# A change to a kernel

A Trainium2 kernel in raw Bass. Each change is traced through the code before it is run; then its result is given, and at the end why.

## The inputs

From the reference program:

~~~python
kernel_name = 'mk_perceiver_d1_seqx_r8_071ef0'
~~~

The reference program's inputs, by name, type and shape:

~~~text
x: float32 [16, 64, 256]
ctx_2048: float32 [16, 1601, 256]
mask_BxSxS2_ff0: float32 [16, 64, 1601]
L0_xattn_wq: float32 [256, 256]
L0_xattn_bq: float32 [256]
L0_xattn_wk: float32 [256, 256]
L0_xattn_bk: float32 [256]
L0_xattn_wv: float32 [256, 256]
L0_xattn_bv: float32 [256]
L0_xattn_wo: float32 [256, 256]
L0_xattn_bo: float32 [256]
L0_attn_W_Q: float32 [16, 256, 16]
L0_attn_W_K: float32 [16, 256, 16]
L0_attn_W_V: float32 [16, 256, 16]
L0_attn_W_G: float32 [256, 256]
L0_attn_W_O: float32 [256, 256]
L0_attn_gn_weight: float32 [256]
L0_attn_gn_bias: float32 [256]
L0_ffn_gate_w: float32 [16, 256]
L0_ffn_w_gate: float32 [16, 256, 176]
L0_ffn_w_up: float32 [16, 256, 176]
L0_ffn_w_down: float32 [16, 176, 256]
L0_ffn_sw_gate: float32 [256, 352]
L0_ffn_sw_up: float32 [256, 352]
L0_ffn_sw_down: float32 [352, 256]
~~~

## The kernel

This version passes the check below. Parts that the changes do not touch are left out, as marked.

~~~python
# ... lines 1 to 5 stand in the diff
F32 = mybir.dt.float32
BF16 = mybir.dt.bfloat16
F32R = mybir.dt.float32r
ACT = mybir.ActivationFunctionType
AX = mybir.AxisListType
P = 128
B, N, C = 16, 64, 256
L = 1601
H, D = 16, 16
KC = C // P
HH = H // KC
TILES = B * N // P
PAIRS = H // 2
# ... lines 19 to 22 left out
CO = [c * CT * P for c in range(NC4)]
# ... lines 24 to 26 left out
E, I, TOPK = 16, 176, 4
# ... lines 28 to 35 left out
def perceiver_program(nc, x, ctx_t, mask, wq, wk_t, wv_t, wo, bq, bo_b, bv_b, w_qkvg, w_o, gnw_t, gnb_t,
                      gate_t, w_gu, w_dn, ident, group_sel, fold_sel, cos_t, sin_t, decay, bk, out):
    with ExitStack() as ctx:
        def sem(name):
            return ctx.enter_context(nc.semaphore(name))
        def sb(stack, name, shape, dt=F32):
            return stack.enter_context(nc.sbuf_tensor(name, shape, dt))
        events = {}
        def ev(name):
            if name not in events:
                events[name] = sem(name)
            return events[name]
        def need(e, name, t):
            e.wait_ge(ev(name), t + 1)
        def hold(e):
            e.nop(nofuse=True)
        bank_s = [ctx.enter_context(nc.psum_tensor(f"scores{n}", [P, 512], F32)) for n in range(3)]
        bank_t = [ctx.enter_context(nc.psum_tensor(f"turned{n}", [P, 512], F32)) for n in range(2)]
        bank_x = ctx.enter_context(nc.psum_tensor("kv_proj", [P, 512], F32))
        bank_c = ctx.enter_context(nc.psum_tensor("chain", [P, 512], F32))
        bank_o = ctx.enter_context(nc.psum_tensor("attn_out", [P, 512], F32))
        ident_f = sb(ctx, "ident_f", [P, P])
        ident_b = sb(ctx, "ident_b", [P, P], BF16)
        o_all = sb(ctx, "o_all", [P, TILES, C])
        qt_all = sb(ctx, "qt_all", [P, KC, TILES * P])
        wo_qt = sb(ctx, "wo_qt", [P, KC, C], BF16)
        swo_b = sb(ctx, "swo_b", [P, C])
        fold = sb(ctx, "fold", [P, 2 * D])
        group = sb(ctx, "group", [P, 2])
        half_exp = sb(ctx, "power", [P, H])
        values0 = sb(ctx, "values0", [P, LT, C])
        mask0 = sb(ctx, "mask0", [P, L])
        wr = values0[:, 0:4 * KC, :].rearrange("p (k z) c -> p k (z c)", k=KC)
        dec = values0[:, 4 * KC:4 * KC + 4, :].rearrange("p z (h n) -> p (z h) n", n=N)
        wor = mask0[:, 0:KC * C].rearrange("p (k n) -> p k n", k=KC)
        gnw, gnb = mask0[:, 2 * C:2 * C + KC], mask0[:, 3 * C:3 * C + KC]
        gw = mask0[:, 4 * C:4 * C + KC * E].rearrange("p (k n) -> p k n", k=KC)
        cost = mask0[:, 5 * C:5 * C + 2 * D].rearrange("p (a d) -> p a d", a=2)
        sint = mask0[:, 5 * C + 2 * D:5 * C + 4 * D].rearrange("p (a d) -> p a d", a=2)
        s_ld = sem("chain_loaded")
        with ExitStack() as ph:
# ... lines 77 to 82 left out
            xs = sb(ph, "x_tile", [P, C])
            bo = sb(ph, "bo", [P, C])
            bv = sb(ph, "bv", [P, C])
            oi = sb(ph, "o_int", [P, C], BF16)
            oqt = sb(ph, "o_int_t", [P, KC, P], BF16)
            fs = sb(ph, "front_scales", [P, 4])
# ... lines 89 to 131 left out
            s_ttr = sem("scores_masked")
# ... lines 133 to 136 left out
            s_pv = sem("pv_done")
            s_oc = sem("attn_out_copied")
# ... lines 139 to 141 left out
            LASTI = TILES - 1
            SLOTS = 2 * PAIRS
# ... lines 144 to 198 left out
            def values(pe, n, bank):
                for h, lt in enumerate(range(2 * n, min(2 * n + 2, LT))):
                    rows = LAST if lt == LT - 1 else P
                    c = min(lt // CT, NC4 - 1)
                    at = lt * P - CO[c]
# ... lines 204 to 219 left out
            def keys_low(dve, n, count, bank):
# ... lines 221 to 224 left out
                dve.scalar_tensor_tensor(kl[:, m, cols], bank[:, 0:CM[c]], bks[:, m:m + 1],
                                         kh[:, m, cols].bitcast(F32), ALU.add, ALU.subtract).then_inc(s_klo, 1)
# ... lines 227 to 230 left out
            bank_4 = [bank_s[0], bank_s[1], bank_s[2], bank_o]
            bank_v = [bank_x, bank_c]
            s_bvo, s_xl, s_xb = sem("biases_loaded"), sem("x_tile_loaded"), sem("x_bias_added")
            s_fd, s_oi, s_oqt, s_y = sem("front_dve"), sem("o_int_ready"), sem("o_int_t_ready"), sem("y_copied")
            s_mv, s_fe, s_rs, s_xn, s_xnt = (sem("front_moments"), sem("front_var_eps"), sem("front_rstd_ready"), sem("xn2_ready"),
# ... lines 236 to 273 stand in the diff
                    dve.wait_ge(s_fd, 9 * t + k)
                    hold(dve)
                o = o_tile(t)
# ... lines 277 to 285 left out
                elif part == 1:
                    link(5, dve.tensor_scalar(o, o, fs[:, 2:3], 127.0, ALU.mult, ALU.min))
                    link(6, dve.tensor_scalar(o, o, -127.0, ROUND, ALU.max, ALU.add))
                    dve.tensor_scalar(oi[:, :], o, -ROUND, None, ALU.add).then_inc(s_oi, 1)
                elif part == 2:
                    dve.wait_ge(s_y, t + 1)
# ... lines 292 to 302 left out
            def front_pool(pool, t, part):
                if part == 0:
                    pool.wait_ge(s_xl, 16 * t + 16)
                    hold(pool)
                    pool.tensor_tensor(xs[:, :], xs[:, :], bo[:, :], ALU.add).then_inc(s_xb, 1)
                else:
                    pool.wait_ge(s_mv, t + 1)
                    hold(pool)
                    pool.tensor_scalar(frs[:, 0:1], fmv[:, 1:2], LN_EPS, None, ALU.add).then_inc(s_fe, 1)
                    pool.wait_ge(s_fe, t + 1)
                    hold(pool)
                    pool.tensor_tensor(frs[:, 1:2], frs[:, 0:1], half_exp[:, 0:1], ALU.pow).then_inc(s_rs, 1)
# ... lines 315 to 382 left out
            def _(sp):
# ... lines 384 to 405 left out
                def tile(i):
                    for s in range(2):
                        for c in range(NC4):
                            load(sp, 2 * i + 2 + s, c)
                        sp.wait_ge(s_ttr, 32 * (2 * i + s + 1))
# ... lines 411 to 418 left out
                for i in range(1, LASTI):
                    tile(i)
                    load_x(sp, i)
                sp.wait_ge(s_pv, SLOTS * LASTI + PAIRS)
                sp.wait_ge(s_ttr, 32 * (B - 1))
                for dst, src in ((wr, w_qkvg), (wor, w_o), (gw, gate_t)):
                    sp.dma_start(dst, src.rearrange("(k p) n -> p k n", p=P)).then_inc(s_ld, 16)
# ... lines 426 to 432 stand in the diff
                def heads_out(hs, s, m):
                    pool.wait_ge(s_oc, 4 * hs + 4)
                    after(pool, s_ot, hs)
                    hold(pool)
                    pool.tensor_tensor(om[:, :, :, :], oc[m][:, :, :, :],
                                       group[:, :].unsqueeze(1).unsqueeze(3).to_broadcast([P, 4, 2, N]),
                                       ALU.mult).then_inc(s_om, 1)
                    pool.wait_ge(s_om, hs + 1)
                    hold(pool)
                    pool.tensor_tensor(ot[s][:, 4 * m:4 * m + 4, :], om[:, :, 0, :], om[:, :, 1, :], ALU.add).then_inc(s_ot, 1)
                def tile(i, first, last):
                    for h in range(4):
# ... lines 445 to 448 left out
                        if h == 0 and not first:
                            front_pool(pool, i - 1, 0)
                        if h == 3 and not first:
                            front_pool(pool, i - 1, 1)
                        if h == 1 and i + 2 < TILES:
                            query_pool(pool, i + 2)
                        if not (first and h == 0):
                            heads_out(hs - 1, ((h - 1) // 2) % 2, 1 - m)
# ... lines 457 to 462 stand in the diff
                    pool.wait_ge(ev("consts_set"), 2)
                    query_pool(pool, 0)
# ... lines 465 to 485 left out
                for i in range(1, LASTI):
                    tile(i, False, False)
# ... lines 488 to 494 stand in the diff
                    hs, m, s = 4 * i + h, h % 2, (h // 2) % 2
                    if m == 0 and c == 0:
                        pe.wait_ge(s_qb, 2 * i + h // 2 + 1)
                    pe.wait_ge(s_klo, 4 * hs + c + 1 if hs > 1 else FIRST_KEYS.index(4 * hs + c) + 1)
                    cols = slice(CO[c], CO[c] + CM[c])
# ... lines 500 to 508 left out
                def turn(i, u, g):
# ... lines 510 to 529 left out
                    bank = turned_bank(n, u, g)
# ... lines 531 to 535 left out
                def pv(n, u, b, project):
# ... lines 537 to 555 left out
                    bank = bank_v[(u + 1) % 2]
# ... lines 557 to 565 left out
                def tokens(b, s, bank):
                    pe.wait_ge(s_ot, 2 * b + 2)
                    pe.wait_ge(s_exp, 8 * b + 8)
                    r = slice(s * N, (s + 1) * N)
                    for p in range(PAIRS):
                        pe.matmul(bank[r, 32 * p:32 * p + 32], ot[s][:, p, :], fold[:, :], start=True, stop=True)
                    for h in range(2):
                        mm = pe.matmul(bank[r, C + PAIRS * h:C + PAIRS * (h + 1)], ident_f[:, h * N:(h + 1) * N], sums[s][:, :],
                                       start=True, stop=True)
                    mm.then_inc(s_otk, 1)
                def tile(i, first, last):
                    for u in range(SLOTS):
# ... lines 578 to 584 left out
                        if project:
# ... lines 586 to 591 left out
                            if u == 9 and not first:
                                pe.wait_ge(s_oqt, i)
                            if u == 11 and not first:
                                pe.wait_ge(s_y, i)
                            if u == 15 and not first:
                                pe.wait_ge(s_xnt, i)
# ... lines 598 to 604 left out
                        if valued:
                            if first and u == 1:
                                pe.wait_ge(s_klo, 9)
                            after(pe, s_oc, n - 1)
                            values(pe, u % PAIRS - 1, bank_v[(u + 1) % 2])
                        hh, c = (h + 2, 0) if j == 3 else (h + 1, j + 1)
                        if n >= ENDS:
# ... lines 612 to 617 stand in the diff
                            turn(i, u, 2)
# ... lines 619 to 623 left out
                        if u % PAIRS == 4 and not (first and u == 4):
                            if valued:
                                pe.wait_ge(s_vo, VN * (b + 1) + u % PAIRS)
                            else:
                                pe.wait_ge(s_oc, n - 1)
# ... lines 629 to 634 left out
                        if u in (8, 10, 14):
                            step = {8: 0, 10: 1, 14: 2}[u]
# ... lines 637 to 705 left out
                for i in range(1, LASTI):
                    tile(i, False, False)
# ... lines 708 to 723 stand in the diff
                    ii, uu = (i, u) if u < SLOTS else (i + 1, u - SLOTS)
# ... lines 725 to 728 left out
                    act.activation(sm[m][j][:, :], sm[m][j][:, :], ACT.Exp, bias=nmin[:, m, j:j + 1], scale=-1.0,
                                   accum_out=sums[s][:, 4 * m + j:4 * m + j + 1]).then_inc(s_exp, 1)
                def turned_out(i, u, g):
# ... lines 732 to 736 left out
                    act.activation(pt[u % 2][0:rows, 4 * g:4 * g + k, :],
                                   turned_bank(n, u, g)[0:rows, 0:k * P].rearrange("p (t n) -> p t n", t=k), ACT.Copy).then_inc(s_ta, 1)
                def out_copied(n, u):
                    m, j = (u // 4) % 2, u % 4
                    act.wait_ge(s_pv, n + 1)
                    act.activation(oc[m][:, j, :, :].rearrange("p h n -> p (h n)"), bank_v[(u + 1) % 2][:, 0:P],
                                   ACT.Copy).then_inc(s_oc, 1)
                def tile(i, first, last):
                    for u in range(SLOTS):
# ... lines 746 to 749 left out
                        valued = u % PAIRS > 0 and not (last and u >= PAIRS)
                        if not (first and u < 2):
                            uo = (u - 2) % SLOTS
# ... lines 753 to 755 left out
                        early = j != 3 and not (last and u + 1 >= SLOTS)
# ... lines 757 to 762 stand in the diff
                        if late:
                            exp(i, u + 1)
                        if valued:
                            values_out(act, 1 - u // PAIRS, u % PAIRS - 1, VN * (b + 1) + u % PAIRS, bank_v[(u + 1) % 2])
# ... lines 767 to 769 left out
                        if first and u in (2, 4, 6):
                            query_act(act, 1, u // 2 - 1, bank_v[(u + 1) % 2], C)
                        if u in (8, 10, 14):
                            step = {8: 0, 10: 1, 14: 2}[u]
                            if not first:
# ... lines 775 to 780 stand in the diff
                        act.activation(cx[c][:, 0], raw[c % 2][:, :, 0:CM[c]], ACT.Copy).then_inc(s_hi, 1)
                    def weights_high(m, name):
                        act.wait_ge(ev(name), 16)
                        act.activation(w_kv[:, m, 0], w_raw[:, m], ACT.Copy).then_inc(s_whi, 1)
# ... lines 785 to 817 left out
                for i in range(1, LASTI):
                    tile(i, False, False)
# ... lines 820 to 829 stand in the diff
                    hs, m, s = 4 * i + h, h % 2, (h // 2) % 2
# ... lines 831 to 833 left out
                    for j in range(4):
# ... lines 835 to 838 left out
                        dve.tensor_tensor_reduce(
                            out=sm[m][j][:, CO[c]:CO[c] + CH[c]], in0=bank_4[j][:, 0:CH[c]],
                            in1=mk[s][:, CO[c]:CO[c] + CH[c]], scale=-1.0, scalar=BIG, op0=ALU.add, op1=ALU.min,
                            accum_out=nmax[:, m, j, c:c + 1]).then_inc(s_ttr, 1)
                    if c == NC4 - 1:
                        dve.wait_ge(s_ttr, 16 * hs + 16)
# ... lines 845 to 853 left out
                def tokens_out(b, t, s, bank):
# ... lines 855 to 859 left out
                    dve.tensor_tensor(o_all[r, bass.ds(t, 1), :].rearrange("p t (a h d) -> p (t a) h d", a=PAIRS, d=D),
                                      bank[r, 0:C].rearrange("p (a h d) -> p a h d", a=PAIRS, d=D),
                                      rtok[r, :, :].rearrange("p h a -> p a h").unsqueeze(3)
                                      .to_broadcast([N, PAIRS, 2, D]), ALU.mult).then_inc(s_tok, 1)
                def tile(i, first, last):
                    for u in range(SLOTS):
# ... lines 866 to 877 left out
                        if not (last and hh > 3):
                            masked(i, hh, c)
                        if u % PAIRS == 4 and not (first and u == 4):
                            b = 2 * i + u // PAIRS - 1
# ... lines 882 to 887 stand in the diff
                            query_dve(dve, i + 2, {1: 0, 5: 1, 6: 2}[u])
                def start():
# ... lines 890 to 895 left out
                    def quantized(m, name):
# ... lines 897 to 906 left out
                        dve.tensor_scalar(w_i[:, m], w_in[:, m], -ROUND, None, ALU.add).then_inc(ev("w_int_ready"), 1)
# ... lines 908 to 927 left out
                    for a in range(KC):
                        dve.tensor_scalar(diag[:, a], ident_f[:, :], w_s[:, KC + a:KC + a + 1], None,
                                          ALU.mult).then_inc(ev("diag_ready"), 1)
# ... lines 931 to 934 left out
                    dve.tensor_copy(swo_b[:, :], bank_o[:, 0:C]).then_inc(ev("w_copied"), 1)
# ... lines 936 to 947 left out
                for i in range(1, LASTI):
# ... lines 949 to 967 stand in the diff
    comb_d = nc.dram_tensor("combine_rows", [E, TILES * P], F32)
# ... lines 969 to 980 left out
    s_wl = [sem(f"expert_w{n}") for n in range(2)]
    s_cs, s_cl = sem("combine_stored"), [sem(f"combine_loaded{n}") for n in range(2)]
    s_guh, s_gu, s_dh, s_dp = sem("wgu_high"), sem("wgu_split"), sem("wdn_high"), sem("wdn_split")
    s_ud, s_dn = sem("up_mm"), sem("down_done")
    def load_weights(sp, j, b):
        if not (isinstance(j, int) and j < 2):
            sp.wait_ge(s_dp, j - 1)
        sp.dma_start(wgu[b][:, :, :, :], w_gu[j]).then_inc(s_wl[b], 16)
        sp.dma_start(wdn[b][:, :], w_dn[j]).then_inc(s_wl[b], 16)
    def split_weights(pool, j, b, r):
        later = not (isinstance(j, int) and j < 2)
        pool.wait_ge(s_wl[b], 32 * (r + 1))
        if later:
            pool.wait_ge(s_ud, 3 if isinstance(j, int) else 2 * (j - 1))
        hold(pool)
        pool.tensor_copy(wgu_p[b][:, 0], wgu[b][:, :, :, :]).then_inc(s_guh, 1)
        pool.wait_ge(s_guh, j + 1)
        pool.tensor_tensor(wgu_p[b][:, 1], wgu[b][:, :, :, :], wgu_p[b][:, 0].bitcast(F32), ALU.subtract).then_inc(s_gu, 1)
        if later:
            pool.wait_ge(s_dn, 3 if isinstance(j, int) else 2 * (j - 1))
            hold(pool)
        pool.tensor_copy(wdn_p[b][:, 0], wdn[b][:, :]).then_inc(s_dh, 1)
        pool.wait_ge(s_dh, j + 1)
        pool.tensor_tensor(wdn_p[b][:, 1], wdn[b][:, :], wdn_p[b][:, 0].bitcast(F32), ALU.subtract).then_inc(s_dp, 1)
    tiles = range(TILES)
    STEPS = TILES + 7
    def lane_sb(name, shape, dt=F32, n=TILES):
        return [sb(ph, f"{name}{t}", shape, dt) for t in range(n)]
    def flat(ap):
        return ap.rearrange("p h d -> p (h d)")
# ... lines 1011 to 1014 left out
    xnt = [qt_all[:, :, t * P:(t + 1) * P] for t in tiles]
    yc = lane_sb("retained", [P, H, D])
    rv = lane_sb("ret_v", [P, C])
    ra = lane_sb("rotated", [P, 2 * H, D])
    rb = lane_sb("rot_sin", [P, 2 * H, D], n=2)
    ysq = [r[:, 0:H, :] for r in ra]
    xn = [flat(r[:, H:2 * H, :]) for r in ra]
    rqb = lane_sb("ret_q_blocks", [P, KC, 2, 2, N])
    rkt = lane_sb("ret_k_t", [P, KC, P])
# ... lines 1024 to 1026 left out
    gt = lane_sb("gate_t", [P, KC, 2 * P], n=TILES // 2)
# ... lines 1028 to 1030 left out
    gst = lane_sb("gn_stats", [P, 4, H])
    bank_a, bank_z, bank_v = bank_t, bank_x, bank_c
    bank_j = [bank_s[0], bank_s[1], bank_s[2], bank_o]
    bank_h = [bank_z] * 3 + [bank_a[0], bank_a[0], bank_j[1], bank_z, bank_z]
    sg = [sb(ph, f"silu{n}", [P, 512]) for n in range(2)]
    su = [sb(ph, f"gated{n}", [P, 512]) for n in range(2)]
# ... lines 1037 to 1042 stand in the diff
    s_yo, s_out = sem("y_added"), sem("out_stored")
    s_rt = sem("route_dve")
    NS = 2 * ST
# ... lines 1046 to 1057 stand in the diff
    def sync(sp):
        def load_combine(j, b):
            lo, hi = (j - ST) * P, (j - ST + 1) * P
            if j >= ST + 2:
                sp.wait_ge(s_aw, NB * (j - 1 - ST))
            cut = (hi - 1) // I * I - lo
            cut = cut if cut > 0 else P // 2
            for r0, r1 in ((0, cut), (cut, P)):
                e = (lo + r0) // I
                sp.dma_start(wc[b][r0:r1, :], comb_d[e:e + 1, :].to_broadcast([r1 - r0, TILES * P])).then_inc(s_cl[b], 16)
        for j in range(4):
            load_weights(sp, j, j % 2)
        sp.wait_ge(ev("combine_ready"), 2)
        sp.dma_start(comb_d[:, :], comb[:, :]).then_inc(s_cs, 16)
        sp.wait_ge(s_cs, 16)
        load_combine(3, 1)
        for j in range(4, JT):
            load_weights(sp, j, j % 2)
            load_combine(j, j % 2)
        for q in range(4):
            sp.wait_ge(s_yo, q + 1)
# ... lines 1079 to 1122 stand in the diff
                pe.wait_ge(ev("ret_ready"), 2 * (t - 1))
            if t >= 5:
                need(pe, "res_done", t - 5)
            for z in range(2):
                for hh in range(KC):
                    for s in range(2):
                        for j in range(4):
                            r, o = slice(32 * j, 32 * j + 32), (2 * z + hh) * P
                            mm = pe.matmul(bank_j[j][s * N:(s + 1) * N, o:o + P],
                                           rkt[t - 1 + z][r, hh, s * N:(s + 1) * N],
                                           rqb[t - 1 + z][r, hh, s].rearrange("p b n -> p (b n)"), start=True, stop=True)
                            if (z, hh, s) == (1, KC - 1, 1):
                                mm.then_inc(ev("sc_done"), 1)
        def ret_values(t):
            pe.wait_ge(ev("ret_ready"), 4 * (t // 2) + 4)
# ... lines 1138 to 1149 left out
        def head_turned(t):
# ... lines 1151 to 1153 left out
            elif t == 5:
                pe.wait_ge(ev("ret_ready"), 2 * TILES)
# ... lines 1156 to 1162 left out
        def out_proj(t):
            need(pe, "ht_ready", t)
            pe.wait_ge(ev("ret_ready"), 4 * min((t + 3) // 2, TILES // 2 - 1) + 2)
            if t:
                need(pe, "res_done", t - 1)
            for k in range(KC):
                mm = pe.matmul(bank_j[2][:, 0:C], ht[t][:, k, :], wor[:, k, :], start=(k == 0), stop=(k == KC - 1))
# ... lines 1170 to 1176 stand in the diff
            for k in range(KC):
                mm = pe.transpose(bank_v[:, k * P:(k + 1) * P], xn[t][:, k * P:(k + 1) * P], ident_f[:, :])
            mm.then_inc(ev("xn3_turned"), 1)
        def logits(t):
            if t == 3:
                pe.wait_ge(ev("ret_ready"), 2 * TILES)
            for a in range(4) if t == 3 else range(t, t + (t > 3)):
                need(pe, "x3s_ready", a)
                for k in range(KC):
# ... lines 1186 to 1192 stand in the diff
            for g, (bank, free, done) in enumerate(((bank_g, s_sg, s_gd), (bank_u, s_su, s_ud))):
                if not (isinstance(jn, int) and jn == 0):
                    pe.wait_ge(free, jn)
                for k, (a, x3, w) in enumerate((a, x3, w) for a in range(KC) for x3, w in ((x3h, 0), (x3h, 1), (x3l, 0))):
                    mm = pe.matmul(bank[:, :], wgu_p[b][:, w, g, a, :], x3[:, a, cols], start=(k == 0), stop=(k == 3 * KC - 1))
                mm.then_inc(done, 1)
        def down(jn, j, b, n, p, first, end=False):
# ... lines 1200 to 1202 left out
            for q in range(4):
                tt = 4 * n + q
# ... lines 1205 to 1219 left out
        def early_up(t):
# ... lines 1221 to 1223 left out
        def early_down(t):
# ... lines 1225 to 1227 left out
        def body(j, b, r):
            for n in range(NB):
                jn = NB * j + n
                up(jn, j, b, n)
                if n == 1:
# ... lines 1233 to 1240 stand in the diff
                for n in range(NB):
                    for a in range(4):
                        mm = pe.transpose(bank_w[n][0:E, a * P:(a + 1) * P], cw[:, 4 * n + a, :], ident_f[:, :])
                    mm.then_inc(ev("cw_turned"), 1)
            shared_up(q)
            if q > EARLY:
                shared_down(q - 1)
# ... lines 1248 to 1265 stand in the diff
            if t >= 4:
                need(dve, "yr_done", t - 4)
            for j in js:
                dve.wait_ge(ev("sc_done"), 2 * (t - 1) + j + 1)
                dve.tensor_tensor(ret[t // 2 % 2][:, j], bank_j[j][:, :].rearrange("p (z a n) -> p z a n", z=2, a=KC),
                                  dec.rearrange("p (a j b) n -> p j a (b n)", a=KC, j=4)[:, j].unsqueeze(1)
                                  .to_broadcast([P, 2, KC, 2 * N]), ALU.mult).then_inc(ev("ret_ready"), 1)
        def decay_first(t):
            pair_decay(t, (0, 2) if t < TILES - 1 else (0, 2, 1, 3))
# ... lines 1275 to 1277 left out
        def head_sums(t):
            need(dve, "yr_done", t)
            dve.tensor_reduce(gst[t][:, 0, :], heads(bank_z[:, 0:C]), AX.X, ALU.add).then_inc(ev("head_sum"), 1)
        def centred(t):
            need(dve, "head_sum", t)
            dve.scalar_tensor_tensor(yc[t][:, :, :], by_head(gst[t][:, 0, :]), -1.0 / D, heads(bank_z[:, 0:C]),
                                     ALU.mult, ALU.add).then_inc(ev("yc_done"), 1)
        def square_sums(t):
            need(dve, "ysq_ready", t)
            dve.tensor_reduce(gst[t][:, 3, :], ysq[t][:, :, :], AX.X, ALU.add).then_inc(ev("gn_sum"), 1)
        def head_normed(t):
# ... lines 1289 to 1294 left out
        def residual(t):
            need(dve, "wo_done", t)
            dve.tensor_tensor(o_all[:, t, :], o_all[:, t, :], bank_j[2][:, 0:C], ALU.add).then_inc(ev("res_done"), 1)
        def moments(t):
# ... lines 1299 to 1336 left out
        def route():
            logits = bank_o[:, 0:TILES * E].rearrange("p (t e) -> p t e", e=E)
# ... lines 1339 to 1353 left out
            link(dve.tensor_tensor(cw[:, :, :], ps[:, :, :], cw[:, :, :], ALU.subtract))
        def weigh():
# ... lines 1356 to 1363 stand in the diff
                for n in range(NB):
                    dve.wait_ge(ev("cw_turned"), n + 1)
# ... lines 1366 to 1374 left out
        for q in range(4):
            if q == 2:
                dve.wait_ge(ev("third_bank_done"), 1)
            if q == 3:
# ... lines 1379 to 1399 stand in the diff
        def head_out(t):
            need(act, "h_turned", t)
            for k in range(KC):
                ins = act.activation(ht[t][:, k, :], bank_h[t][:, k * P:(k + 1) * P], ACT.Identity, bias=gnb[:, k:k + 1],
                                     scale=gnw[:, k:k + 1])
            ins.then_inc(ev("ht_affine"), 1)
        def normed_out(t):
            need(act, "xn3_turned", t)
            act.activation(flat(x3s[t][:, :, :]), bank_v[:, 0:C], ACT.Copy).then_inc(ev("x3s_ready"), 1)
            need(act, "x3s_ready", t)
            act.activation(x3h[:, :, t * P:(t + 1) * P], x3s[t][:, :, :], ACT.Copy).then_inc(ev("x3h_ready"), 1)
        def silu(jn, p):
# ... lines 1412 to 1414 left out
            act.activation(sg[p][:, :], bank_g[:, :], ACT.Silu).then_inc(s_sg, 1)
        def high(jn, p, weighed):
# ... lines 1417 to 1422 left out
            act.activation(ah[p][:, :], su[p][:, :], ACT.Copy).then_inc(s_ah, 1)
# ... lines 1424 to 1426 left out
        def early_high(t):
            if t < EARLY:
                high(t, t % 2, False)
        def body(j, b, r):
# ... lines 1431 to 1437 stand in the diff
        for q in range(EARLY, len(SEQ)):
            silu(q, q % 2)
            high(q, q % 2, False)
        expert_loop(act, body)
    def gpsimd(pool, front):
        def head_roots(t):
            need(pool, "gn_sum", t)
            hold(pool)
            pool.tensor_scalar(gst[t][:, 1, :], gst[t][:, 3, :], 1.0 / D, GN_EPS, ALU.mult, ALU.add).then_inc(ev("gn_eps"), 1)
            need(pool, "gn_eps", t)
            pool.tensor_tensor(gst[t][:, 2, :], gst[t][:, 1, :], half_exp[:, :], ALU.pow).then_inc(ev("gn_root"), 1)
        def row_root(t):
            need(pool, "ln3", t)
            hold(pool)
            pool.tensor_scalar(rstd[t][:, 0:1], mv[t][:, 1:2], LN_EPS, None, ALU.add).then_inc(ev("ln3_eps"), 1)
            need(pool, "ln3_eps", t)
            hold(pool)
            pool.tensor_tensor(rstd[t][:, 1:2], rstd[t][:, 0:1], half_exp[:, 0:1], ALU.pow).then_inc(ev("ln3_root"), 1)
        def low_part(t):
            need(pool, "x3h_ready", t)
            pool.tensor_tensor(x3l[:, :, t * P:(t + 1) * P], x3s[t][:, :, :], x3h[:, :, t * P:(t + 1) * P].bitcast(F32),
# ... lines 1459 to 1471 stand in the diff
    f = np.float32
    ident = np.eye(P, dtype=f)
    fold = (p[:, None] % (2 * D) == np.arange(2 * D)[None]).astype(f)
    group = (p[:, None] // D % 2 == np.arange(2)[None]).astype(f)
    pos = (p % N).astype(f)
    hd = D // 2
    xscale = (np.arange(0, D, 2, dtype=f) + f(0.4 * D)) / f(1.4 * D)
    scale = xscale[None, :] ** (pos[:, None] / f(64))
# ... lines 1480 to 1530 left out
~~~

## The check

Each version is built for the chip and then run in the instruction-level simulator with its race detector on. The run must end, and the outputs must be finite and agree with the reference within bounds. A version can fail by a data race, a semaphore race, a deadlock, NaN or inf, wrong values, a read of memory that it has not written, or a refusal by the build. The simulator fills memory that was never written with NaN and refuses most reads of bytes that still belong to an earlier tile.

## Change 1, to the kernel above

~~~diff
--- before.py
+++ after.py
@@ -1,5 +1,6 @@
 from collections import namedtuple
 from contextlib import ExitStack
+from functools import partial
 import concourse.bass as bass
 from concourse import mybir
 from concourse.alu_op_type import AluOpType as ALU
@@ -236,38 +237,38 @@
                                              sem("xn2_t_ready"))
             s_ft = sem("front_mm")
             bulk.close()
-            rest = retention_and_experts(nc, ph, sb, sem, ev, need, hold, bank_s, bank_t, bank_x, bank_c, bank_o, ident_f,
-                                         o_all, group, half_exp, qt_all, wr, wor, gw, gnw, gnb, cost, sint, dec, s_ld, s_xnt,
-                                         w_gu, w_dn, out)
             def o_tile(t):
                 return o_all[:, bass.ds(t, 1), :].rearrange("p t c -> p (t c)")
-            def front_pe(pe, t, step, bank):
+            def front_pe(pe, t, step, bank, at=0):
                 if step == 0:
                     pe.wait_ge(s_oi, t + 1)
                     hold(pe)
                     for k in range(KC):
-                        mm = pe.transpose(bank[:, :].bitcast(BF16)[:, k * P:(k + 1) * P], oi[:, k * P:(k + 1) * P], ident_b[:, :])
+                        mm = pe.transpose(bank[:, :].bitcast(BF16)[:, 2 * at + k * P:2 * at + (k + 1) * P], oi[:, k * P:(k + 1) * P], ident_b[:, :])
                 elif step == 1:
                     pe.wait_ge(s_oqt, t + 1)
                     for k in range(KC):
-                        mm = pe.matmul(bank[:, 0:C], oqt[:, k, :], wo_qt[:, k, :], start=(k == 0), stop=(k == KC - 1))
+                        mm = pe.matmul(bank[:, at:at + C], oqt[:, k, :], wo_qt[:, k, :], start=(k == 0), stop=(k == KC - 1))
                 else:
                     pe.wait_ge(s_xn, t + 1)
                     for k in range(KC):
-                        mm = pe.transpose(bank[:, k * P:(k + 1) * P], xs[:, k * P:(k + 1) * P], ident_f[:, :])
+                        mm = pe.transpose(bank[:, at + k * P:at + (k + 1) * P], xs[:, k * P:(k + 1) * P], ident_f[:, :])
                 mm.then_inc(s_ft, 1)
-            def front_act(act, t, step, bank):
+            def front_act(act, t, step, bank, at=0):
                 act.wait_ge(s_ft, 3 * t + step + 1)
                 if step == 0:
-                    act.activation(oqt[:, :, :].rearrange("p k n -> p (k n)"), bank[:, :].bitcast(BF16)[:, 0:C], ACT.Copy).then_inc(s_oqt, 1)
+                    act.activation(oqt[:, :, :].rearrange("p k n -> p (k n)"), bank[:, :].bitcast(BF16)[:, 2 * at:2 * at + C], ACT.Copy).then_inc(s_oqt, 1)
                 elif step == 1:
                     hold(act)
-                    act.activation(o_tile(t), bank[:, 0:C], ACT.Identity, scale=fs[:, 1:2]).then_inc(s_y, 1)
+                    act.activation(o_tile(t), bank[:, at:at + C], ACT.Identity, scale=fs[:, 1:2]).then_inc(s_y, 1)
                 else:
                     act.wait_ge(s_qb, 2 * t + 2)
                     hold(act)
-                    act.activation(qt_all[:, :, bass.ds(t * P, P)], bank[:, 0:C].rearrange("p (k n) -> p k n", k=KC),
+                    act.activation(qt_all[:, :, bass.ds(t * P, P)], bank[:, at:at + C].rearrange("p (k n) -> p k n", k=KC),
                                    ACT.Copy).then_inc(s_xnt, 1)
+            rest = retention_and_experts(nc, ph, sb, sem, ev, need, hold, bank_s, bank_t, bank_x, bank_c, bank_o, ident_f,
+                                         o_all, group, half_exp, qt_all, wr, wor, gw, gnw, gnb, cost, sint, dec, s_ld, s_xnt, s_y, s_ttr, front_pe, front_act,
+                                         w_gu, w_dn, out)
             def front_dve(dve, t, part):
                 def link(k, ins):
                     ins.then_inc(s_fd, 1)
@@ -426,7 +427,7 @@
                 for dst, src in ((gnw, gnw_t), (gnb, gnb_t), (cost, cos_t), (sint, sin_t), (dec, decay)):
                     sp.dma_start(dst, src).then_inc(s_ld, 16)
                 load_x(sp, LASTI)
-                sp.wait_ge(s_pv, SLOTS * TILES)
+                sp.wait_ge(s_ttr, 32 * B)
                 rest.sync(sp)
             @blk.gpsimd
             def _(pool):
@@ -457,6 +458,8 @@
                         if m == 1 and not last:
                             for c in range(NC4):
                                 split(pool, b + 2, c)
+                        if last and h == 3:
+                            rest.gpsimd_early(pool)
                 def start():
                     pool.memset(half_exp[:, :], -0.5).then_inc(ev("consts_set"), 1)
                     pool.memset(ones[:, :], 1.0).then_inc(ev("consts_set"), 1)
@@ -488,7 +491,7 @@
                 tile(LASTI, False, True)
                 heads_out(4 * LASTI + 3, 1, 1)
                 front_pool(pool, LASTI, 0)
-                rest.gpsimd(pool, lambda: front_pool(pool, LASTI, 1))
+                rest.gpsimd(pool, lambda t: front_pool(pool, LASTI, 1) if t == 4 else None)
             @blk.tensor
             def _(pe):
                 def scores(i, h, c):
@@ -612,6 +615,8 @@
                             turn(i, u, 2)
                             if hh < 4:
                                 scores(i, hh, c)
+                            if u >= 12:
+                                rest.tensor_early(pe, u)
                             turn(i, u, 3)
                         elif u % PAIRS == 0:
                             scores(i, hh, c)
@@ -708,16 +713,10 @@
                 tile(LASTI, False, True)
                 pv(SLOTS * TILES - 1, SLOTS - 1, B - 1, False)
                 pe.wait_ge(s_oc, SLOTS * TILES - 1)
-                def last_front(step):
-                    if step == 0:
-                        pe.wait_ge(s_oc, SLOTS * TILES)
-                        tokens(B - 1, 1, bank_x)
-                    elif step < 3:
-                        front_pe(pe, LASTI, step - 1, bank_x)
-                    elif step == 3:
-                        pe.wait_ge(ev("ret_ready"), 4)
-                        front_pe(pe, LASTI, 2, bank_o)
-                rest.tensor(pe, last_front)
+                def last_tokens():
+                    pe.wait_ge(s_oc, SLOTS * TILES)
+                    tokens(B - 1, 1, bank_x)
+                rest.tensor(pe, last_tokens)
             @blk.scalar
             def _(act):
                 def exp(i, u):
@@ -757,6 +756,8 @@
                         late = j == 3 and not (last and u + 1 >= SLOTS)
                         if early:
                             exp(i, u + 1)
+                        if last and u == SLOTS - 1:
+                            rest.rotated_out(act, 0)
                         turned_out(i, u, 0 if n < ENDS else 2)
                         if project:
                             keys_high(act, 4 * (h % 2) + j, 9 + n, bank_v[u % 2])
@@ -775,6 +776,8 @@
                                 front_act(act, i - 1, step, bank_v[(u + 1) % 2])
                             if i + 2 < TILES:
                                 query_act(act, i + 2, step, bank_v[(u + 1) % 2], C)
+                        if last and u >= 14:
+                            rest.scalar_early(act, u)
                 def start():
                     def context_high(c):
                         act.wait_ge(s_raw[c % 2], 16 * (c // 2 + 1))
@@ -820,10 +823,8 @@
                 tile(LASTI, False, True)
                 for n in (SLOTS * TILES - 2, SLOTS * TILES - 1):
                     out_copied(n, n % SLOTS)
-                def last_front(step):
-                    if 0 < step < 4:
-                        front_act(act, LASTI, step - 1, bank_o if step == 3 else bank_x)
-                rest.scalar(act, last_front)
+                rest.gate_out(act, 0)
+                rest.scalar(act)
             @blk.vector
             def _(dve):
                 def masked(i, h, c):
@@ -882,6 +883,8 @@
                             tokens_out(b, i if u > PAIRS else i - 1, 1 - u // PAIRS, bank_v[(u + 1) % 2])
                         if u in (4, 5, 11, 13) and not first:
                             front_dve(dve, i - 1, {4: 0, 5: 1, 11: 2, 13: 3}[u])
+                        if last and u >= 12:
+                            rest.vector_early(dve, u)
                         if first and u < 2:
                             query_dve(dve, 1, u + 1)
                         if u in (1, 5, 6) and i + 2 < TILES:
@@ -949,19 +952,20 @@
                     tile(i, False, False)
                 tile(LASTI, False, True)
                 def last_front(step):
-                    if step == 0:
+                    if step == 2:
                         tokens_out(B - 1, LASTI, 1, bank_x)
                         front_dve(dve, LASTI, 0)
+                    elif step == 3:
                         front_dve(dve, LASTI, 1)
-                    elif step == 2:
+                    elif step == 4:
                         front_dve(dve, LASTI, 2)
-                    elif step == 3:
+                    elif step == 5:
                         front_dve(dve, LASTI, 3)
                 rest.vector(dve, last_front)
-Rest = namedtuple("Rest", "sync gpsimd tensor scalar vector")
+Rest = namedtuple("Rest", "sync gpsimd tensor scalar vector gpsimd_early tensor_early scalar_early vector_early rotated_out gate_out")
 def retention_and_experts(nc, ph, sb, sem, ev, need, hold, bank_s, bank_t, bank_x, bank_c, bank_o, ident_f,
-                          o_all, group, half_exp, qt_all, wr, wor, gw, gnw, gnb, cost, sint, dec, s_ld, s_xnt,
-                          w_gu, w_dn, out):
+                          o_all, group, half_exp, qt_all, wr, wor, gw, gnw, gnb, cost, sint, dec, s_ld, s_xnt, s_y, s_ttr,
+                          front_mm, front_copy, w_gu, w_dn, out):
     x3h = sb(ph, "x3_high", [P, KC, TILES * P], F32R)
     x3l = sb(ph, "x3_low", [P, KC, TILES * P], F32R)
     comb = sb(ph, "comb", [E, TILES * P])
@@ -1037,6 +1041,10 @@
     ah = [sb(ph, f"acts_high{n}", [P, 512], F32R) for n in range(2)]
     al = [sb(ph, f"acts_low{n}", [P, 512], F32R) for n in range(2)]
     bank_y = bank_j
+    bank_r = [bank_s[0], bank_s[1]] + [bank_a[t % 2] for t in range(2, TILES)]
+    bank_rv = [bank_s[2][:, 0:C], bank_o[:, 0:C]] + [bank_v[:, 0:C]] * (TILES - 2)
+    bank_gate = [bank_s[2]] + [bank_j[0]] * (TILES // 2 - 1)
+    FRONT_AT = {3: 0, 4: 1, 6: 2}
     bank_g, bank_u, bank_w = bank_t[0], bank_t[1], (bank_x, bank_c)
     s_gd = sem("gate_mm")
     s_sg, s_su, s_aw, s_ah, s_al = (sem(n) for n in ("silu_done", "gated_done", "acts_done", "acts_high_done", "acts_low_done"))
@@ -1046,12 +1054,97 @@
     NB = TILES * P // 512
     SEQ = [(0, 0), (1, 0), (0, 1), (1, 1), (2, 0), (2, 1)]
     EARLY = 2
+    def queries_keys(pe, t):
+        if t >= 4:
+            need(pe, "rk_ready", t - 2)
+        if t == TILES - 1:
+            pe.wait_ge(s_xnt, TILES)
+        for k in range(KC):
+            mm = pe.matmul(bank_r[t][:, :], xnt[t][:, k, :], wr[:, k, 0:2 * C], start=(k == 0), stop=(k == KC - 1))
+        mm.then_inc(ev("qk_done"), 1)
+    def rotated_turned(pe, t):
+        need(pe, "qk_rot", t)
+        rot = flat(ra[t][:, :, :])
+        for c in range(2 * KC):
+            mm = pe.transpose(bank_r[t][:, c * P:(c + 1) * P], rot[:, c * P:(c + 1) * P], ident_f[:, :])
+        mm.then_inc(ev("qk_turned"), 1)
+    def ret_v_proj(pe, t):
+        if t >= 7:
+            need(pe, "x3s_ready", t - 7)
+        elif t > 2:
+            need(pe, "rv_ready", t - 1)
+        if t == 5:
+            pe.wait_ge(s_y, TILES)
+        if t in FRONT_AT:
+            front_mm(pe, TILES - 1, FRONT_AT[t], bank_v, C)
+        for k in range(KC):
+            mm = pe.matmul(bank_rv[t], xnt[t][:, k, :], wr[:, k, 2 * C:3 * C], start=(k == 0), stop=(k == KC - 1))
+        mm.then_inc(ev("v_done"), 1)
+    def pair_gate(pe, t):
+        if t % 2:
+            return
+        if t:
+            pe.wait_ge(ev("ret_ready"), 2 * t - 3)
+        for m in range(KC):
+            for k in range(KC):
+                mm = pe.matmul(bank_gate[t // 2][:, 2 * m * P:2 * (m + 1) * P], wr[:, k, 3 * C + m * P:3 * C + (m + 1) * P],
+                               qt_all[:, k, t * P:(t + 2) * P], start=(k == 0), stop=(k == KC - 1))
+        mm.then_inc(ev("gate_done"), 1)
+    def rotate(dve, t):
+        need(dve, "qk_done", t)
+        qk = bank_r[t][:, :].rearrange("p (a h d) -> p a h d", a=2, d=D)
+        dve.tensor_tensor(ra[t][:, :, :].rearrange("p (a h) d -> p a h d", a=2), qk,
+                          cost[:, :, :].unsqueeze(2).to_broadcast([P, 2, H, D]), ALU.mult)
+        for z in range(2):
+            zs, zo = slice(8 * z, 8 * z + 8), slice(8 - 8 * z, 16 - 8 * z)
+            tt = dve.tensor_tensor(rb[t % 2][:, :, zs].rearrange("p (a h) d -> p a h d", a=2), qk[:, :, :, zo],
+                                   sint[:, :, zs].unsqueeze(2).to_broadcast([P, 2, H, D // 2]), ALU.mult)
+        tt.then_inc(ev("rot_terms"), 1)
+        need(dve, "rot_terms", t)
+        dve.tensor_tensor(ra[t][:, :, :], ra[t][:, :, :], rb[t % 2][:, :, :], ALU.add).then_inc(ev("qk_rot"), 1)
+    def rotated_out(act, t):
+        need(act, "qk_turned", t)
+        for b in range(2):
+            act.activation(rqb[t][:, :, :, b, :], bank_r[t][:, 0:C].rearrange("p (k s n) -> p k s n", k=KC, s=2),
+                           ACT.Identity, scale=group[:, b:b + 1])
+        act.activation(flat(rkt[t][:, :, :]), bank_r[t][:, C:2 * C], ACT.Copy).then_inc(ev("rk_ready"), 1)
+    def ret_v_out(act, t):
+        need(act, "v_done", t)
+        act.activation(rv[t][:, :], bank_rv[t], ACT.Copy).then_inc(ev("rv_ready"), 1)
+        if t in FRONT_AT:
+            front_copy(act, TILES - 1, FRONT_AT[t], bank_v, C)
+    def gate_out(act, t):
+        if t % 2:
+            return
+        need(act, "gate_done", t // 2)
+        act.activation(flat(gt[t // 2][:, :, :]), bank_gate[t // 2][:, :], ACT.Silu).then_inc(ev("gate_ready"), 1)
+    def tensor_early(pe, u):
+        if u == 12:
+            pe.wait_ge(s_ld, 16 * 8)
+            pe.wait_ge(s_ttr, 32 * B)
+        if u in (12, 13):
+            queries_keys(pe, u - 12)
+            ret_v_proj(pe, u - 12)
+        else:
+            rotated_turned(pe, u - 14)
+        if u == 14:
+            need(pe, "rv_ready", 0)
+            pair_gate(pe, 0)
+    def vector_early(dve, u):
+        if u in (12, 13):
+            rotate(dve, u - 12)
+    def scalar_early(act, u):
+        if u == 14:
+            ret_v_out(act, 0)
+            ret_v_out(act, 1)
+        elif u == 15:
+            rotated_out(act, 1)
     def expert_loop(e, body):
         with e.Fori(1, (JT - 1) // 2) as r:
             body(2 * r + 1, 1, r)
             body(2 * r + 2, 0, r + 1)
     def steps(*parts):
-        for step in range(STEPS):
+        for step in range(3, STEPS):
             for behind, part in parts:
                 if 0 <= step - behind < TILES:
                     part(step - behind)
@@ -1079,44 +1172,15 @@
             sp.dma_start(out.rearrange("(t p) c -> p t c", p=P)[:, 2 * q:2 * q + 2, :],
                          o_all[:, 2 * q:2 * q + 2, :]).then_inc(s_out, 16)
         sp.wait_ge(s_out, 64)
+    def gpsimd_early(pool):
+        for j in range(2):
+            split_weights(pool, j, j, 0)
     def tensor(pe, front):
-        def queries_keys(t):
-            if t >= 2:
-                need(pe, "rk_ready", t - 2)
-            if t == TILES - 1:
-                pe.wait_ge(s_xnt, TILES)
-            for k in range(KC):
-                mm = pe.matmul(bank_a[t % 2][:, :], xnt[t][:, k, :], wr[:, k, 0:2 * C], start=(k == 0), stop=(k == KC - 1))
-            mm.then_inc(ev("qk_done"), 1)
-        def rotated_turned(t):
-            need(pe, "qk_rot", t)
-            rot = flat(ra[t][:, :, :])
-            for c in range(2 * KC):
-                mm = pe.transpose(bank_a[t % 2][:, c * P:(c + 1) * P], rot[:, c * P:(c + 1) * P], ident_f[:, :])
-            mm.then_inc(ev("qk_turned"), 1)
-        def ret_v_proj(t):
-            if t >= 7:
-                need(pe, "x3s_ready", t - 7)
-            elif t:
-                need(pe, "rv_ready", t - 1)
-            for k in range(KC):
-                mm = pe.matmul(bank_v[:, 0:C], xnt[t][:, k, :], wr[:, k, 2 * C:3 * C], start=(k == 0), stop=(k == KC - 1))
-            mm.then_inc(ev("v_done"), 1)
-        def pair_gate(t):
-            if t % 2:
-                return
-            if t:
-                pe.wait_ge(ev("ret_ready"), 2 * t - 3)
-            for m in range(KC):
-                for k in range(KC):
-                    mm = pe.matmul(bank_j[0][:, 2 * m * P:2 * (m + 1) * P], wr[:, k, 3 * C + m * P:3 * C + (m + 1) * P],
-                                   qt_all[:, k, t * P:(t + 2) * P], start=(k == 0), stop=(k == KC - 1))
-            mm.then_inc(ev("gate_done"), 1)
         def pair_scores(t):
             if t % 2 == 0:
                 return
-            if t == 3:
-                pe.wait_ge(s_xnt, TILES)
+            if t == 1:
+                need(pe, "rv_ready", 1)
             need(pe, "rk_ready", t)
             need(pe, "gate_ready", t // 2)
             if t > 1:
@@ -1170,7 +1234,10 @@
             mm.then_inc(ev("wo_done"), 1)
         def normed_turned(t):
             need(pe, "xn3_ready", t)
-            if t + 6 < TILES:
+            if t == 0:
+                pe.wait_ge(s_xnt, TILES)
+                need(pe, "rv_ready", 6)
+            elif t + 6 < TILES:
                 need(pe, "rv_ready", t + 6)
             else:
                 need(pe, "x3s_ready", t - 1)
@@ -1186,7 +1253,6 @@
                     mm = pe.matmul(bank_j[3][:, a * E:(a + 1) * E], x3s[a][:, k, :], gw[:, k, :],
                                    start=(k == 0), stop=(k == KC - 1))
                 mm.then_inc(ev("logits_done"), 1)
-        pe.wait_ge(s_ld, 16 * 8)
         def up(jn, j, b, n):
             pe.wait_ge(s_gu, j + 1)
             cols = slice(n * 512, (n + 1) * 512)
@@ -1233,8 +1299,13 @@
                     down(jn - 1, j, b, 0, 0, False)
                 else:
                     down(jn - 1, j - 1, 1 - b, 1, 1, False)
-        steps((5, head_turned), (1, pair_scores), (0, queries_keys), (3, ret_values), (0, ret_v_proj), (1, pair_gate),
-              (0, front), (0, rotated_turned), (5, out_proj), (7, logits), (6, normed_turned), (10, early_up), (11, early_down))
+        queries_keys(pe, 2)
+        ret_v_proj(pe, 2)
+        front()
+        pair_scores(1)
+        rotated_turned(pe, 2)
+        steps((5, head_turned), (1, pair_scores), (0, partial(queries_keys, pe)), (3, ret_values), (0, partial(ret_v_proj, pe)),
+              (1, partial(pair_gate, pe)), (0, partial(rotated_turned, pe)), (5, out_proj), (7, logits), (6, normed_turned), (10, early_up), (11, early_down))
         for q in range(EARLY, len(SEQ)):
             if q == len(SEQ) - 1:
                 pe.wait_ge(ev("cw_ready"), 1)
@@ -1248,18 +1319,6 @@
         expert_loop(pe, body)
         down(NB * JT - 1, JT - 1, (JT - 1) % 2, 1, 1, False, end=True)
     def vector(dve, front):
-        def rotate(t):
-            need(dve, "qk_done", t)
-            qk = bank_a[t % 2][:, :].rearrange("p (a h d) -> p a h d", a=2, d=D)
-            dve.tensor_tensor(ra[t][:, :, :].rearrange("p (a h) d -> p a h d", a=2), qk,
-                              cost[:, :, :].unsqueeze(2).to_broadcast([P, 2, H, D]), ALU.mult)
-            for z in range(2):
-                zs, zo = slice(8 * z, 8 * z + 8), slice(8 - 8 * z, 16 - 8 * z)
-                tt = dve.tensor_tensor(rb[t % 2][:, :, zs].rearrange("p (a h) d -> p a h d", a=2), qk[:, :, :, zo],
-                                       sint[:, :, zs].unsqueeze(2).to_broadcast([P, 2, H, D // 2]), ALU.mult)
-            tt.then_inc(ev("rot_terms"), 1)
-            need(dve, "rot_terms", t)
-            dve.tensor_tensor(ra[t][:, :, :], ra[t][:, :, :], rb[t % 2][:, :, :], ALU.add).then_inc(ev("qk_rot"), 1)
         def pair_decay(t, js):
             if t % 2 == 0:
                 return
@@ -1356,8 +1415,13 @@
             link(dve.tensor_reduce(rs[:, 1, :], cw[:, :, :], AX.X, ALU.add))
             link(dve.reciprocal(rr[:, 1, :], rs[:, 1, :]))
             dve.tensor_tensor(cw[:, :, :], cw[:, :, :], by_tile(rr[:, 1, :]), ALU.mult).then_inc(ev("cw_ready"), 1)
+        rotate(dve, 2)
+        front(2)
+        decay_first(1)
+        front(3)
+        later = lambda t: front(t) if t > 3 else None
         steps((2, decay_rest), (4, square_sums), (11, early_product), (5, gated), (11, early_low), (1, decay_first), (6, normed),
-              (0, rotate), (0, front), (4, head_normed), (3, head_sums), (3, centred), (5, residual), (5, moments))
+              (0, partial(rotate, dve)), (0, later), (4, head_normed), (3, head_sums), (3, centred), (5, residual), (5, moments))
         route()
         for q in range(EARLY, len(SEQ)):
             if q == len(SEQ) - 1:
@@ -1379,21 +1443,7 @@
                 dve.wait_ge(s_dn, NB * JT)
             y = o_all[:, 2 * q:2 * q + 2, :].rearrange("p t c -> p (t c)")
             dve.tensor_tensor(y, y, bank_y[q][:, :], ALU.add).then_inc(s_yo, 1)
-    def scalar(act, front):
-        def rotated_out(t):
-            need(act, "qk_turned", t)
-            for b in range(2):
-                act.activation(rqb[t][:, :, :, b, :], bank_a[t % 2][:, 0:C].rearrange("p (k s n) -> p k s n", k=KC, s=2),
-                               ACT.Identity, scale=group[:, b:b + 1])
-            act.activation(flat(rkt[t][:, :, :]), bank_a[t % 2][:, C:2 * C], ACT.Copy).then_inc(ev("rk_ready"), 1)
-        def ret_v_out(t):
-            need(act, "v_done", t)
-            act.activation(rv[t][:, :], bank_v[:, 0:C], ACT.Copy).then_inc(ev("rv_ready"), 1)
-        def gate_out(t):
-            if t % 2:
-                return
-            need(act, "gate_done", t // 2)
-            act.activation(flat(gt[t // 2][:, :, :]), bank_j[0][:, :], ACT.Silu).then_inc(ev("gate_ready"), 1)
+    def scalar(act):
         def squared(t):
             need(act, "yc_done", t)
             act.activation(ysq[t][:, :, :], yc[t][:, :, :], ACT.Square).then_inc(ev("ysq_ready"), 1)
@@ -1431,7 +1481,10 @@
             for n in range(NB):
                 silu(NB * j + n, n)
                 high(NB * j + n, n, True)
-        steps((5, head_out), (11, early_high), (0, ret_v_out), (1, gate_out), (0, front), (3, squared), (0, rotated_out),
+        ret_v_out(act, 2)
+        rotated_out(act, 2)
+        steps((5, head_out), (11, early_high), (0, partial(ret_v_out, act)), (1, partial(gate_out, act)), (3, squared),
+              (0, partial(rotated_out, act)),
               (6, normed_out), (10, early_silu))
         act.wait_ge(s_rt, 2)
         act.activation(es[:, :, :], es[:, :, :], ACT.Exp).then_inc(ev("rt_exp"), 1)
@@ -1459,13 +1512,10 @@
                               ALU.subtract).then_inc(ev("x3l_ready"), 1)
         def body(j, b, r):
             split_weights(pool, j, b, r)
-        for j in range(2):
-            split_weights(pool, j, j, 0)
-        front()
-        steps((4, head_roots), (7, low_part), (5, row_root))
+        steps((4, head_roots), (0, front), (7, low_part), (5, row_root))
         body(2, 0, 1)
         expert_loop(pool, body)
-    return Rest(sync, gpsimd, tensor, scalar, vector)
+    return Rest(sync, gpsimd, tensor, scalar, vector, gpsimd_early, tensor_early, scalar_early, vector_early, rotated_out, gate_out)
 def shape_tables():
     import numpy as np
     p = np.arange(P)
~~~

### Trace

1. Diff in order.
- Import of `partial`.
- `front_pe`/`front_act` gain a column offset `at`. `rest` is built after them and receives `s_y`, `s_ttr` and both functions.
- SP waits `s_ttr >= 32*B` instead of `s_pv >= SLOTS*TILES`.
- Pool splits weights 0 and 1 in the last tile at h == 3. `front_pool(LASTI, 1)` moves to step 4.
- PE runs `tensor_early` at u 12..15, DVE `vector_early` at 12, 13, ACT `scalar_early` at 14, 15 and `rotated_out(0)` at 15.
- The last front moves from `bank_x`/`bank_o` to `bank_c` columns C..2C (PE steps 3, 4, 6). Tiles 0 and 1 use `bank_s` and `bank_o`.
- All `steps` start at 3, with tile 2 written out by hand.

2. Names. `front_pe`, `front_act` and `o_tile` are defined before `rest`. The `Rest` tuple has 11 fields and 11 values. `partial(queries_keys, pe)` matches `(pe, t)`. `rotate` takes `(dve, t)` and is wrapped the same way. `gate_out(act, 0)` and `rotated_out(act, 0)` are exported.

3. Are the score banks free at PE u == 12? The `hh, c` line gives u = 10 as (3, 3) and u = 11 as (4, 0), so the last scores come at u = 10. Four increments over four chunks per hs and 32 hs make 512 = `32 * B`. PE waits for 512, so DVE has read all four banks.

4. Is `wr` loaded? Three plus five DMAs of 16 give 128, and `pe.wait_ge(s_ld, 16 * 8)` asks for that. SP issues them after `s_pv >= 120` and `s_ttr >= 480`. PE passes pv 119 before slot 124, so SP is not held by the new wait. `cost` and `sint` reach DVE through `qk_done`, which follows that wait.

5. Early PSUM banks. queries_keys(0) and (1) write `bank_s[0]` and `bank_s[1]`; v(0) writes `bank_s[2][:, 0:C]`, v(1) writes `bank_o[:, 0:C]`. The transposes reuse `bank_r[t]` after `qk_rot`, when rotate has read it. pair_gate(0) fills `bank_s[2]` after `need(pe, "rv_ready", 0)`. pair_scores(1) takes all four banks after `rv_ready` 1 (bank_o), `rk_ready` 1 (banks 0, 1) and `gate_ready` 0 (bank 2). Every one is covered.

6. Progress of the early part. DVE rotate(0) ends slot 12 and rotate(1) ends slot 13. Slot 13's `front_dve` part 3 needs Pool's part 1, which Pool issues at h == 3 ahead of `gpsimd_early`. PE u = 14 needs `qk_rot` 1 and then `rv_ready` 1 from the end of ACT's slot 14. This PE wait stands before `turn(i, u, 3)`. Could ACT's slot 14 need turn 3, or a later turn, before `scalar_early`? The printed `turned_out(i, u, 0 if n < ENDS else 2)` needs turn 2, which is earlier on PE. ACT lines 767 to 769 are left out, so a cycle there is neither shown nor excluded.

7. ACT slot 15 waits `qk_turned` 1, produced at PE u = 14, then `qk_turned` 2, produced at PE u = 15. Neither printed PE line at those points waits for a later ACT step.

8. Pool. `gpsimd_early` waits for `s_wl`, which SP raises after `load_x(LASTI)` and 512. `load_x` is left out; the natural holder is front 6's use of `xs` at PE u = 14, whose Pool input is issued before `gpsimd_early`. heads_out(30) also comes before it, and heads_out(31) comes later and is needed only by `last_tokens`. No printed cycle.

9. Tile 2. `bank_t[0]` has no wait for t = 2, but the last pv precedes it on PE and consumes the copied turns. `ret_v_proj(2)` writes `bank_c`; slot 126 used `bank_v[(14 + 1) % 2]` = bank_c, and `s_oc >= 127` says it was copied. `tokens(15)` writes `bank_x` after `s_oc >= 128`. The read of `bank_x` by `tokens_out` precedes the DVE decays that release ret_values(0) through `ret_ready >= 4`.

10. Front in the upper half. With at = 256, the bf16 slice starts at 512 and covers fp32 columns 256..383, inside the bank.
- t = 3: `rv_ready` 3, `s_oi >= 8`, transposes, then v(3).
- t = 4: `rv_ready` 4 and `s_oqt >= 8`, so ACT is out of the bank before PE writes it.
- t = 5: `rv_ready` and `s_y >= 8`.
- t = 6: `s_xn >= 8`, then v(6).
- normed_turned(0) waits `s_xnt >= 8` and `rv_ready` 7; v(7) waits `x3s_ready` 1.
The Trainium skill's PSUM page warns that two engines in one bank and quadrant collide even on disjoint columns. These waits keep them apart. A start flag clears bits of the whole bank on the quadrants its matmul writes, but no group is open across it.

11. Loop by steps. Step 3: DVE has done front(2), decay_first(1), front(3), so `s_oi` is 8. Step 4: PE front 1, ACT copy raises `s_y` to 8, DVE part 2 raises `s_mv`, Pool head_roots(0) and then the root. head_roots(0) needs square_sums(0), which DVE issues before part 2. Step 5: DVE part 3 raises `s_xn`. Step 6: transposes and `s_xnt` 8. Step 7: queries_keys(7) waits for it and pair_gate(6) follows. Last steps: unchanged waits.

12. Removed waits. `s_xnt` at pair_scores(3) guarded `bank_o`, which the last front no longer uses. `ret_ready >= 4` before front 2 guarded the same bank. `rk_ready` for t = 2, 3 falls away because banks 0 and 1 of `bank_t` hold no earlier tile.

13. SBUF reuse. `bulk.close()` precedes the allocations of `rest`, so `ra`, `rv`, `rqb`, `wgu` and `wgu_p` may lie over attention buffers. `sm` and `pt` are live until slot 127, while writes now start at slot 124. The allocation lines are left out. The SP wait was changed to the end of the score reads, which fits buffers of keys and masks, but nothing printed shows the addresses.

14. Weighing: no printed line gives a fault. The riskiest accesses are the early SBUF writes over closed `bulk` space, and the PE wait for `rv_ready` ahead of turn 3. The riskiest visible access, the front in the upper half of `bank_c`, is closed by `s_oqt`, `s_y` and `s_xnt`. The forecast is a pass, with a race over reused SBUF as the main alternative.

Verdict before the run: it passes the check (chance of passing: 66 in 100).

### Result

The version deadlocked.

~~~text
DeadlockException: Deadlock detected!
simulate(): machine quiescent with 24 timeline(s) still parked — deadlock:
  Core 0: PE waits for ACT, ACT waits for PE.
  The program has branches, so an instruction said to be still to come may never run.
  Core 0: PE is stuck at I-11167 (Matmult, kernel.py:1090): rv_ready (Sem203) is 0 and must be >= 1. ACT I-14384 (Activation, kernel.py:1113) would add 1, but comes 3 instructions after I-14378, where ACT is stuck; 7 more instructions would add to it.
  Core 0: ACT is stuck at I-14378 (Activation, kernel.py:736): turned (Sem128) is 507 and must be >= 508. PE I-11172 (Matmult, kernel.py:536) would add 1, but comes 4 instructions after I-11167, where PE is stuck; 4 more instructions would add to it.
  Core 0: SP is stuck at I-262 (DMACopy, kernel.py:319): front_mm (Sem153) is 20 and must be >= 21. PE I-11177 (Matmult, kernel.py:255) wo
~~~

## Trying a fix

Step 6 named this cycle. PE line 1090 parks at `rv_ready` 0 of 1 before slot 14's `turn(i, u, 3)`; ACT line 736 needs that turn's `turned` 508, ahead of `ret_v_out`, likely in omitted lines 767 to 769. SP's message is cut. Gate matmuls must follow slot 14's turn.

~~~diff
--- before.py
+++ after.py
@@ -1128,5 +1128,5 @@
         else:
             rotated_turned(pe, u - 14)
-        if u == 14:
+        if u == 15:
             need(pe, "rv_ready", 0)
             pair_gate(pe, 0)
~~~

At u == 15 PE has issued slot 14's last turn and front transposes, so ACT can finish slot 14 and raise `rv_ready`. `gate_out(act, 0)` still follows slot 15, and `gate_done` keeps its count. `rotated_out(act, 1)` uses a transpose issued before the moved wait. The main risk is a race over reused SBUF, which the deadlock may have hidden, since `gpsimd_early` and the rotated writes had not run. Chance of passing: 66 in 100.

The patched version passed the check.

The pass confirms that moving the wait behind slot 14's last turn cures the cycle; the patched version was not run on a chip. Calling `ret_v_out(act, 0)` before ACT's slot 14 copies would also break the cycle, so the forecast's "must follow" was too strong. The forecast's "the rotated writes had not run" is false for `ra[0]`: PE had passed `need(pe, "qk_rot", t)` for t = 0. The call that makes the copy stands in left-out lines; the message gives its order ahead of `ret_v_out` on ACT.

## Why change 1 failed

The deciding rule comes from the code and the message: a queue cannot reach an increment that stands behind its own unmet wait. Before the change `pair_gate` followed all the turns on PE, so its waits held back none of them. A chip would hang too, since the Trainium skill's page on debugging hangs lists unsatisfiable semaphore waits as a cause.

The trace in hindsight. Step 6 reached the right place and stopped. It tested only the printed `turned_out(i, u, 0 if n < ENDS else 2)`, which needs turn 2, and left the reader of turn 3 open.

The printed code pointed to that reader: L = 1601 gives 13 row tiles, hence four groups of up to four. In the late slots PE makes group 2 and then group 3, and ACT's first copy there is group 2. A copy of group 3 in the same slot was the natural reading, and `scalar_early` is the last call of that slot.

Step 14's "no printed line gives a fault" therefore weighed this too lightly, although it listed the wait among the riskiest places. Step 8's guess that `load_x` waits for front 6 at u = 14 agrees with the message. The race over reused SBUF that step 13 feared did not appear: the patched version keeps the early writes and passes.

To carry over. When a cross-engine wait is inserted into an engine's queue, list everything that must happen before the awaited increment, through other engines too. Check that none of it stands after the new wait on the waiting engine's queue.
